# A change to a kernel

A Trainium2 kernel in Tile for eight cores. Each change is traced through the code before it is run; then its result is given, and at the end why.

## The inputs

From the reference program:

~~~python
kernel_name = 'mk_xattn_ffn_d2_seqx_r4_bf8dc0'
~~~

The reference program's inputs, by name, type and shape, before any split over the cores:

~~~text
x: bfloat16 [4, 1024, 256]
ctx_1024: bfloat16 [4, 64, 256]
L0_xattn_key_down: bfloat16 [8, 256, 64]
L0_xattn_query_down: bfloat16 [8, 256, 64]
L0_xattn_query_down_bias: bfloat16 [8, 1, 64]
L0_xattn_value_down: bfloat16 [8, 256, 64]
L0_xattn_value_up: bfloat16 [8, 64, 256]
L0_ffn_Wg: bfloat16 [256, 8]
L0_ffn_W1: bfloat16 [8, 256, 1024]
L0_ffn_b1: bfloat16 [8, 1024]
L0_ffn_W2: bfloat16 [8, 1024, 256]
L0_ffn_b2: bfloat16 [8, 256]
L0_ffn_Ws1: bfloat16 [256, 1024]
L0_ffn_bs1: bfloat16 [1024]
L0_ffn_Ws2: bfloat16 [1024, 256]
L0_ffn_bs2: bfloat16 [256]
L1_xattn_Wq: bfloat16 [256, 256]
L1_xattn_bq: bfloat16 [256]
L1_xattn_Wk: bfloat16 [256, 256]
L1_xattn_bk: bfloat16 [256]
L1_xattn_Wv: bfloat16 [256, 256]
L1_xattn_bv: bfloat16 [256]
L1_xattn_Wo: bfloat16 [256, 256]
L1_xattn_bo: bfloat16 [256]
L1_ffn_clip_x: bfloat16 [1]
L1_ffn_clip_down: bfloat16 [1]
L1_ffn_w_gate: bfloat16 [704, 256]
L1_ffn_w_up: bfloat16 [704, 256]
L1_ffn_w_down: bfloat16 [256, 704]
~~~

## The kernel

This version passes the check below.

~~~python
from concourse import mybir
import concourse.bass as bass
FP = mybir.dt.float32
BF = mybir.dt.bfloat16
HF = mybir.dt.float16
U32 = mybir.dt.uint32
ACT = mybir.ActivationFunctionType
ALU = mybir.AluOpType
AX = mybir.AxisListType
NB = 15
NS = 13
MAGIC = 12582912.0
def input_shard_spec():
    return {"x": (("core_a", "core_b"), "hbm", None), "ctx_1024": (("core_a", "core_b"), None, None)}
def kernel(tc, ins, outs):
    nc = tc.nc
    V, S, G, PE = nc.vector, nc.scalar, nc.gpsimd, nc.tensor
    out = outs[0]
    x, ctx = ins["x"], ins["ctx_1024"]
    GRP = [list(range(8))]
    ET = mybir.EngineType
    ORDER = {ET.PE, ET.Activation, ET.DVE, ET.Pool, ET.SP}
    with tc.sbuf_pool(name="cst", bufs=1) as C, tc.sbuf_pool(name="wk", bufs=2) as W, tc.sbuf_pool(name="we", bufs=4) as WE, \
            tc.psum_pool(name="pmm", bufs=4) as PM, tc.psum_pool(name="ptr", bufs=2) as PT, \
            tc.psum_pool(name="pac", bufs=1) as PA:
        state = {}
        with tc.manual_schedule(engines=ORDER):
            part1(tc, ins, C, W, WE, PM, PT, PA, state)
        part2(tc, out, C, W, PM, PT, GRP, ORDER, state)
def part1(tc, ins, C, W, WE, PM, PT, PA, state):
    ET = mybir.EngineType
    nc = tc.nc
    V, S, G, PE = nc.vector, nc.scalar, nc.gpsimd, nc.tensor
    x, ctx = ins["x"], ins["ctx_1024"]
    def mm_ps(nm):
        return PM.tile([128, 512], FP, name=nm, tag="mm")
    def load(eng, shape, src, name, dt=BF):
        t = C.tile(shape, dt, name=name)
        eng.dma_start(out=t[:], in_=src)
        return t
    xs = load(nc.sync, [128, 4, 256], x[0].rearrange("(t p) d -> p t d", p=128), "xs")
    cx = load(nc.scalar, [64, 256], ctx[0], "cx")
    kd = C.tile([128, 2, 8, 64], BF, name="kd")
    qd = C.tile([128, 2, 8, 64], BF, name="qd", tag="qo")
    vd = C.tile([128, 2, 8, 64], BF, name="vd")
    for nm, t, en in (("query_down", qd, nc.scalar), ("key_down", kd, nc.sync), ("value_down", vd, nc.sync)):
        for k in range(2):
            en.dma_start(out=t[:, k], in_=ins["L0_xattn_" + nm][:, k * 128:(k + 1) * 128, :].rearrange("h p a -> p h a"))
    S.preload_act_table_set("natural_log_exp_and_others")
    rows = C.tile([80, 128], BF, name="rows")
    nc.sync.dma_start(out=rows[0:4, :], in_=ins["L0_xattn_query_down_bias"].rearrange("h o a -> (h o a)").rearrange("(r c) -> r c", c=128))
    nc.sync.dma_start(out=rows[4:68, :], in_=ins["L0_ffn_b1"].rearrange("e (r c) -> (e r) c", c=128))
    nc.sync.dma_start(out=rows[68:76, :], in_=ins["L0_ffn_bs1"].rearrange("(r c) -> r c", c=128))
    nc.sync.dma_start(out=rows[76:78, :], in_=ins["L1_xattn_bq"].rearrange("(r c) -> r c", c=128))
    nc.sync.dma_start(out=rows[78:80, :], in_=ins["L1_xattn_bk"].rearrange("(r c) -> r c", c=128))
    vu = load(nc.sync, [128, 4, 256], ins["L0_xattn_value_up"].rearrange("h c t -> (h c) t").rearrange("(j p) t -> p j t", p=128), "vu")
    wg = load(nc.sync, [128, 2, 8], ins["L0_ffn_Wg"].rearrange("(k p) e -> p k e", p=128), "wg")
    w1s = load(nc.sync, [128, 2, 1024], ins["L0_ffn_Ws1"].rearrange("(k p) f -> p k f", p=128), "w1s")
    w2s = load(nc.sync, [128, 8, 256], ins["L0_ffn_Ws2"].rearrange("(k p) d -> p k d", p=128), "w2s")
    b1n = load(nc.sync, [8, 1024], ins["L0_ffn_b1"][:, :], "b1n")
    wa = C.tile([128, 4, 2, 256], BF, name="wa", tag="wx")
    for i, n in enumerate("qkvo"):
        nc.sync.dma_start(out=wa[:, i], in_=ins["L1_xattn_W" + n].rearrange("(k p) d -> p k d", p=128))
    b2x = C.tile([9, 256], BF, name="b2x")
    nc.sync.dma_start(out=b2x[0:8, :], in_=ins["L0_ffn_b2"][:, :])
    nc.sync.dma_start(out=b2x[8:9, :], in_=ins["L0_ffn_bs2"].rearrange("(o d) -> o d", o=1))
    bvo = C.tile([1, 2, 256], BF, name="bvo")
    nc.sync.dma_start(out=bvo[:, 0, :], in_=ins["L1_xattn_bv"].rearrange("(o d) -> o d", o=1))
    nc.sync.dma_start(out=bvo[:, 1, :], in_=ins["L1_xattn_bo"].rearrange("(o d) -> o d", o=1))
    wgu = C.tile([128, 2, 6, 256], BF, name="wgu")
    V.memset(wgu[:, :, 5, :], 0.0)
    for i, n in enumerate(("gate", "up")):
        nc.sync.dma_start(out=wgu[:, i, 0:5, :], in_=ins["L1_ffn_w_" + n][0:640].rearrange("(k p) d -> p k d", p=128))
        nc.sync.dma_start(out=wgu[0:64, i, 5, :], in_=ins["L1_ffn_w_" + n][640:704])
    wdn = load(nc.sync, [128, 2, 704], ins["L1_ffn_w_down"].rearrange("(k p) i -> p k i", p=128), "wdn")
    clip = C.tile([128, 2], BF, name="clip")
    nc.sync.dma_start(out=clip[:, 0:1], in_=ins["L1_ffn_clip_x"].rearrange("(o d) -> o d", o=1).to_broadcast([128, 1]))
    nc.sync.dma_start(out=clip[:, 1:2], in_=ins["L1_ffn_clip_down"].rearrange("(o d) -> o d", o=1).to_broadcast([128, 1]))
    idf = C.tile([128, 128], FP, name="idf")
    G.memset(idf[:], 1.0)
    G.affine_select(out=idf[:], in_=idf[:], pattern=[[-1, 128]], compare_op=ALU.is_equal, fill=0.0, base=0, channel_multiplier=1)
    wrm = C.tile([128, 512], BF, name="wrm")
    V.memset(wrm[:], 1.0)
    eps = C.tile([128, 1], FP, name="eps")
    V.memset(eps[:], 1e-5)
    onesr = C.tile([1, 128], BF, name="onesr")
    V.memset(onesr[:], 1.0)
    onesf = C.tile([1, 128], FP, name="onesf")
    V.memset(onesf[:], 1.0)
    mg = C.tile([128, 1], FP, name="mg")
    V.memset(mg[:], MAGIC)
    idb = C.tile([128, 128], BF, name="idb")
    V.tensor_copy(idb[:], idf[:])
    idh = C.tile([128, 128], HF, name="idh")
    V.tensor_copy(idh[:], idf[:])
    kb = C.tile([128, 4, 128], HF, name="kb")
    vb = C.tile([128, 4, 128], HF, name="vb")
    G.memset(kb[:], 0.0)
    G.memset(vb[:], 0.0)
    sel = C.tile([128, 1024], BF, name="sel")
    G.memset(sel[:], -1.0)
    G.affine_select(out=sel[:], in_=sel[:], pattern=[[1, 1024]], compare_op=ALU.is_ge, fill=0.0, base=0, channel_multiplier=-64)
    G.affine_select(out=sel[:], in_=sel[:], pattern=[[-1, 1024]], compare_op=ALU.is_ge, fill=0.0, base=63, channel_multiplier=64)
    sel0 = C.tile([16, 512], BF, name="sel0")
    G.tensor_tensor(out=sel0[:], in0=sel[0:16, 0:512], in1=sel[0:16, 512:1024], op=ALU.add)
    acc = [PA.tile([128, 2, 256], FP, name=f"acc{b}") for b in range(2)]
    def ra(t):
        return acc[t // 2][:, t % 2]
    def ln_stats(src, pr, nm):
        st = W.tile([128, 2, 6], FP, name=nm + "st", tag="lnst", bufs=4)
        mv = W.tile([128, 2, 2], FP, name=nm + "mv", tag="lnmv", bufs=4)
        for i in range(2):
            V.bn_stats(st[:, i], src(pr * 2 + i))
        for i in range(2):
            V.bn_aggr(mv[:, i], st[:, i])
        rs = W.tile([128, 2], FP, name=nm + "rs", tag="lnrs", bufs=4)
        S.activation(rs[:], mv[:, :, 1], ACT.Ln, bias=eps[:])
        S.activation(rs[:], rs[:], ACT.Exp, scale=-0.5)
        return mv, rs
    def ln_apply(src, dst, pr, mv, rs, nm, act=False):
        for i in range(2):
            t = pr * 2 + i
            if act:
                nb = W.tile([128, 1], FP, name=nm + "nb", tag="lnnb", bufs=4)
                G.tensor_scalar(out=nb[:], in0=mv[:, i, 0:1], scalar1=rs[:, i:i + 1], scalar2=-1.0, op0=ALU.mult, op1=ALU.mult)
                S.activation(dst[:, t], src(t), ACT.Identity, scale=rs[:, i:i + 1], bias=nb[:])
            else:
                V.tensor_scalar(out=dst[:, t], in0=src(t), scalar1=mv[:, i, 0:1], scalar2=rs[:, i:i + 1], op0=ALU.subtract, op1=ALU.mult)
    def transpose_pair(xn, xT, pr, nm, eng):
        p = PT.tile([128, 2, 2, 128], HF, name=nm + "p", tag="tr")
        for i in range(2):
            for k in range(2):
                PE.transpose(p[:, k, i], xn[:, pr * 2 + i, k * 128:(k + 1) * 128], idh[:])
        o = xT[:, :, pr * 256:(pr + 1) * 256].rearrange("p k (i c) -> p k i c", c=128)
        if eng is S:
            S.copy(o, p[:])
        else:
            V.tensor_copy(o, p[:])
    def warm(p, n):
        for i in range(n):
            PE.matmul(p, lhsT=wrm[:, 0:128], rhs=wrm[:, 0:256], start=True, stop=True)
    pw = mm_ps("pwarm")
    warm(pw[:, 0:256], 16)
    cT = C.tile([128, 2, 128], BF, name="cT")
    pc = PT.tile([128, 2, 64], BF, name="pc", tag="tr")
    for k in range(2):
        PE.transpose(pc[:, k], cx[:, k * 128:(k + 1) * 128], idb[0:64, 0:64])
    V.tensor_copy(cT[:, :, 0:64], pc[:])
    G.tensor_copy(cT[:, :, 64:128], cT[:, :, 0:64])
    xn0 = C.tile([128, 4, 256], HF, name="xn0", tag="xn")
    xT0 = C.tile([128, 2, 512], HF, name="xT0", tag="xT02")
    xsrc = lambda t: xs[:, t]
    lns = [ln_stats(xsrc, pr, "xn0") for pr in range(2)]
    for pr in range(2):
        ln_apply(xsrc, xn0, pr, *lns[pr], "xn0")
    for b in range(2):
        PE.matmul(acc[b][:].rearrange("p a b -> p (a b)"), lhsT=idb[:], rhs=xs[:, 2 * b:2 * b + 2].rearrange("p a b -> p (a b)"), start=True, stop=True)
    pk = mm_ps("pk")
    for j in range(4):
        for k in range(2):
            PE.matmul(pk[:, j * 64:(j + 1) * 64], lhsT=kd[:, k, 2 * j:2 * j + 2, :].rearrange("p h a -> p (h a)"), rhs=cT[:, k, 0:64], start=k == 0, stop=k == 1)
    warm(pw[:, 0:256], 12)
    transpose_pair(xn0, xT0, 0, "xT0", S)
    transpose_pair(xn0, xT0, 1, "xT0", V)
    S.copy(kb[0:64, :, 0:64], pk[0:64, 0:256].rearrange("p (j c) -> p j c", c=64))
    S.copy(kb[64:128, :, 64:128], pk[64:128, 0:256].rearrange("p (j c) -> p j c", c=64))
    pb = PT.tile([128, 80], BF, name="pb", tag="tr")
    PE.transpose(pb[:], rows[:], idb[0:80, 0:80])
    bc = C.tile([128, 80], FP, name="bc")
    V.tensor_copy(bc[:], pb[:])
    qT = C.tile([128, 4, 512], HF, name="qT", tag="qx")
    for j in range(4):
        p = mm_ps("pq")
        for k in range(2):
            PE.matmul(p[:], lhsT=qd[:, k, 2 * j:2 * j + 2, :].rearrange("p h a -> p (h a)"), rhs=xT0[:, k], start=k == 0, stop=k == 1)
        if j % 2:
            V.tensor_scalar(out=qT[:, j], in0=p[:], scalar1=bc[:, j:j + 1], scalar2=None, op0=ALU.add)
        else:
            S.activation(qT[:, j], p[:], ACT.Identity, bias=bc[:, j:j + 1])
    pvd = PT.tile([128, 4, 64], FP, name="pvd", tag="tr")
    for j in range(4):
        for k in range(2):
            PE.matmul(pvd[:, j], lhsT=vd[:, k, 2 * j:2 * j + 2, :].rearrange("p h a -> p (h a)"), rhs=cT[:, k, 0:64], start=k == 0, stop=k == 1)
    S.copy(vb[0:64, :, 0:64], pvd[0:64])
    S.copy(vb[64:128, :, 64:128], pvd[64:128])
    vv = C.tile([128, 4, 256], HF, name="vv")
    m16 = C.tile([128, 8, 64], BF, name="m16")
    m64 = C.tile([128, 8, 2, 16], BF, name="m64")
    iota8i = C.tile([128, 8], mybir.dt.int32, name="iota8i")
    iota8 = C.tile([128, 8], FP, name="iota8")
    pa, tl = {}, {}
    def stS(t):
        pa[t] = mm_ps("ps")
        for j in range(4):
            PE.matmul(pa[t][:, j * 128:(j + 1) * 128], lhsT=qT[:, j, t * 128:(t + 1) * 128], rhs=kb[:, j], start=True, stop=True)
    def stM(pr):
        mx = W.tile([128, 2, 8], FP, name="mx")
        for i in range(2):
            V.tensor_reduce(out=mx[:, i], in_=pa[pr * 2 + i][:].rearrange("p (h k) -> p h k", k=64), op=ALU.max, axis=AX.X)
        mhl = W.tile([128, 2, 16], HF, name="mhl")
        V.tensor_copy(mhl[:, :, 0:8], mx[:])
        V.tensor_tensor(out=mhl[:, :, 8:16], in0=mx[:], in1=mhl[:, :, 0:8], op=ALU.subtract)
        pm = PT.tile([16, 2, 128], HF, name="pm", tag="tr")
        p2 = PT.tile([128, 512], FP, name="ps2", tag="tr")
        if pr == 0:
            warm(p2[:, 0:256], 6)
        for i in range(2):
            PE.transpose(pm[:, i], mhl[:, i], idh[:])
        mT = W.tile([16, 2, 128], HF, name="mT")
        S.copy(mT[:], pm[:])
        for i in range(2):
            t = pr * 2 + i
            if i:
                p2 = PT.tile([128, 512], FP, name="ps2", tag="tr")
            PE.matmul(p2[:], lhsT=mT[:, i], rhs=sel0[:], start=True, stop=False)
            for j in range(4):
                PE.matmul(p2[:, j * 128:(j + 1) * 128], lhsT=qT[:, j, t * 128:(t + 1) * 128], rhs=kb[:, j], start=False, stop=j == 3)
            ex = W.tile([128, 512], HF, name="ex", bufs=3)
            S.activation(ex[:], p2[:], ACT.Exp)
            tl[t] = ex
    def stE(t):
        e = W.tile([128, 512], HF, name="e", bufs=3)
        V.tensor_tensor(out=e[:], in0=pa[t][:], in1=tl[t][:], op=ALU.mult)
        sm = W.tile([128, 8], FP, name="sm", bufs=4)
        V.tensor_reduce(out=sm[:], in_=e[:].rearrange("p (h k) -> p h k", k=64), op=ALU.add, axis=AX.X, apply_absolute_value=True)
        V.tensor_scalar(out=sm[:], in0=sm[:], scalar1=1.0, scalar2=None, op0=ALU.add)
        V.reciprocal(sm[:], sm[:])
        en = W.tile([128, 512], HF, name="en", bufs=3)
        (V if t == 3 else G).tensor_tensor(out=en[:].rearrange("p (h k) -> p h k", k=64), in0=e[:].rearrange("p (h k) -> p h k", k=64),
                        in1=sm[:].unsqueeze(2).to_broadcast([128, 8, 64]), op=ALU.mult)
        tl[t] = en
    eTs = {}
    def stTa(t):
        pt = PT.tile([128, 4, 128], HF, name="pt", tag="tr")
        for j in range(4):
            PE.transpose(pt[:, j], tl[t][:, j * 128:(j + 1) * 128], idh[:])
        eTs[t] = W.tile([128, 4, 128], HF, name="eT")
        S.copy(eTs[t][:], pt[:])
    def stTb(t):
        for j in range(4):
            PE.matmul(ra(t), lhsT=eTs[t][:, j], rhs=vv[:, j], start=False, stop=True, skip_group_check=True)
    def vup():
        for jj in range(2):
            p = PT.tile([128, 2, 256], FP, name="pvv", tag="tr")
            for j in range(2):
                PE.matmul(p[:, j], lhsT=vb[:, jj * 2 + j], rhs=vu[:, jj * 2 + j], start=True, stop=True)
            S.copy(vv[:, jj * 2:jj * 2 + 2], p[:])
    for t in range(4):
        stS(t)
    stM(0)
    stM(1)
    vup()
    stE(0)
    stE(1)
    stTa(0)
    stE(2)
    stTa(1)
    stTb(0)
    stE(3)
    stTa(2)
    stTb(1)
    l0 = ln_stats(ra, 0, "xn1")
    stTa(3)
    stTb(2)
    stTb(3)
    G.iota(iota8i[:], pattern=[[1, 8]], base=0, channel_multiplier=0)
    I32 = mybir.dt.int32
    U = C.tile([128, 128], HF, name="U")
    G.memset(U[:], 1.0)
    G.affine_select(out=U[:], in_=U[:], pattern=[[1, 128]], compare_op=ALU.is_ge, fill=0.0, base=-1, channel_multiplier=-1)
    SU = C.tile([8, 5, 8], HF, name="SU")
    G.memset(SU[:, 0], 1.0)
    G.memset(SU[:, 1:5], 128.0)
    G.affine_select(out=SU[:], in_=SU[:], pattern=[[0, 5], [1, 8]], compare_op=ALU.is_ge, fill=0.0, base=-1, channel_multiplier=-1)
    ii = C.tile([128, 160], I32, name="ii")
    c9 = C.tile([9, 512], HF, name="c9")
    G.memset(c9[:], 1.0)
    G.iota(ii[:, 0:128], pattern=[[1, 128]], base=1, channel_multiplier=0)
    G.iota(ii[:, 128:143], pattern=[[128, 15]], base=0, channel_multiplier=0)
    G.iota(ii[:, 143:158], pattern=[[1, 15]], base=0, channel_multiplier=0)
    G.iota(ii[:, 158:159], pattern=[[1, 1]], base=0, channel_multiplier=1)
    G.memset(m16[:], 1.0)
    G.affine_select(out=m16[:], in_=m16[:], pattern=[[-16, 8], [0, 64]], compare_op=ALU.is_ge, fill=0.0, base=0, channel_multiplier=1)
    G.affine_select(out=m16[:], in_=m16[:], pattern=[[16, 8], [0, 64]], compare_op=ALU.is_ge, fill=0.0, base=15, channel_multiplier=-1)
    G.memset(m64[:], 1.0)
    G.affine_select(out=m64[:], in_=m64[:], pattern=[[0, 8], [-64, 2], [0, 16]], compare_op=ALU.is_ge, fill=0.0, base=0, channel_multiplier=1)
    G.affine_select(out=m64[:], in_=m64[:], pattern=[[0, 8], [64, 2], [0, 16]], compare_op=ALU.is_ge, fill=0.0, base=63, channel_multiplier=-1)
    xn1 = C.tile([128, 4, 256], HF, name="xn1")
    xT1 = C.tile([128, 2, 512], HF, name="xT1")
    pw2 = mm_ps("pwarm2")
    warm(pw2[:, 0:256], 12)
    ln_apply(ra, xn1, 0, *l0, "xn1", act=True)
    transpose_pair(xn1, xT1, 0, "xT1", S)
    l1 = ln_stats(ra, 1, "xn1")
    ln_apply(ra, xn1, 1, *l1, "xn1")
    V.tensor_copy(iota8[:], iota8i[:])
    io1 = C.tile([128, 128], HF, name="io1")
    V.tensor_copy(io1[:], ii[:, 0:128])
    iof = C.tile([128, 30], FP, name="iof")
    V.tensor_copy(iof[:], ii[:, 128:158])
    pcol = C.tile([8, 1], HF, name="pcol")
    V.tensor_copy(pcol[:], ii[0:8, 158:159])
    waT = C.tile([128, 4, 2, 256], BF, name="waT")
    def prep_wa(i):
        p = PT.tile([128, 2, 256], BF, name="pwa", tag="tr")
        for ke in range(2):
            for kk in range(2):
                PE.transpose(p[:, kk, ke * 128:(ke + 1) * 128], wa[:, i, ke, kk * 128:(kk + 1) * 128], idb[:])
        S.copy(waT[:, i], p[:])
    transpose_pair(xn1, xT1, 1, "xT1", V)
    pl = PT.tile([128, 4, 8], FP, name="pl", tag="tr")
    for t in range(4):
        for k in range(2):
            PE.matmul(pl[:, t], lhsT=xT1[:, k, t * 128:(t + 1) * 128], rhs=wg[:, k], start=k == 0, stop=k == 1)
    lg = C.tile([128, 4, 8], FP, name="lg")
    V.tensor_copy(lg[:], pl[:])
    top = C.tile([128, 4, 8], FP, name="top")
    tix = C.tile([128, 4, 8], U32, name="tix")
    for t in range(4):
        V.max(top[:, t], lg[:, t])
    dv = C.tile([128, 4], FP, name="dv")
    V.tensor_tensor(out=dv[:], in0=top[:, :, 1], in1=top[:, :, 0], op=ALU.subtract)
    S.activation(dv[:], dv[:], ACT.Exp)
    for t in range(4):
        V.max_index(tix[:, t], top[:, t], lg[:, t])
    tif = C.tile([128, 4, 2], FP, name="tif")
    V.tensor_copy(tif[:], tix[:, :, 0:2])
    oh = C.tile([128, 2, 4, 8], FP, name="oh")
    M = C.tile([128, 4, 8], HF, name="M")
    for i in range(2):
        V.tensor_tensor(out=oh[:, i], in0=iota8[:].unsqueeze(1).to_broadcast([128, 4, 8]), in1=tif[:, :, i:i + 1].to_broadcast([128, 4, 8]), op=ALU.is_equal)
    V.tensor_tensor(out=M[:], in0=oh[:, 0], in1=oh[:, 1], op=ALU.add)
    nb1 = C.tile([8, 1], FP, name="nb1")
    nb = C.tile([8, 1], FP, name="nb")
    nbh = C.tile([8, 1], HF, name="nbh")
    nbB = C.tile([8, 128], HF, name="nbB")
    E = C.tile([8, NB], HF, name="E")
    wt2 = C.tile([128, 2, 4], FP, name="wt2")
    ebi = C.tile([1, NB + 1], mybir.dt.int32, name="ebi")
    bcol = C.tile([128, 8, NB], FP, name="bcol")
    vslot = C.tile([128, 4, NB], FP, name="vslot")
    wslt = C.tile([128, 4, NB], HF, name="wslt")
    cw = C.tile([128, 4, 8], HF, name="cw")
    def route1():
        pcn = PT.tile([8, 1], FP, name="pcn", tag="tr")
        for t in range(4):
            PE.matmul(pcn[:], lhsT=M[:, t], rhs=wrm[:, 0:1], start=t == 0, stop=t == 3)
        V.tensor_scalar(out=nb1[:], in0=pcn[:], scalar1=1.0 / 128.0, scalar2=127.0 / 128.0 - 0.498, op0=ALU.mult, op1=ALU.add)
        V.tensor_scalar(out=nb1[:], in0=nb1[:], scalar1=MAGIC, scalar2=None, op0=ALU.add)
        V.tensor_scalar(out=nb[:], in0=nb1[:], scalar1=-MAGIC, scalar2=None, op0=ALU.add)
        V.tensor_copy(nbh[:], nb[:])
        V.tensor_scalar(out=nbB[:], in0=wrm[0:8, 0:128], scalar1=nb[:], scalar2=None, op0=ALU.mult)
    def route2():
        psc = PT.tile([8, 1], FP, name="psc", tag="tr")
        PE.matmul(psc[:], lhsT=SU[:, 0], rhs=nbh[:], start=True, stop=True)
        st = C.tile([8, 1], FP, name="st8")
        V.tensor_copy(st[:], psc[:])
        V.tensor_tensor(out=nb1[:], in0=st[:], in1=nb[:], op=ALU.add)
        E1 = C.tile([8, NB], FP, name="E1")
        V.tensor_scalar(out=E1[:], in0=iof[0:8, 15:30], scalar1=st[:], scalar2=None, op0=ALU.is_ge)
        V.scalar_tensor_tensor(out=E[:], in0=iof[0:8, 15:30], scalar=nb1[:], in1=E1[:], op0=ALU.is_lt, op1=ALU.mult)
        peb = PT.tile([1, NB + 1], FP, name="peb", tag="tr")
        PE.matmul(peb[:, 0:NB], lhsT=pcol[:], rhs=E[:], start=True, stop=True)
        PE.matmul(peb[:, NB:NB + 1], lhsT=nbh[:], rhs=wrm[0:8, 0:1], start=True, stop=True)
        V.tensor_copy(ebi[:], peb[:])
    def route3():
        R = PT.tile([128, 4, 8], FP, name="R", tag="tr")
        PE.matmul(R[:].rearrange("p a b -> p (a b)"), lhsT=nbB[:], rhs=SU[:, 1:5].rearrange("p a b -> p (a b)"), start=True, stop=False)
        for t in range(4):
            for t2 in range(t):
                PE.matmul(R[:, t], lhsT=wrm[:, 0:128], rhs=M[:, t2], start=False, stop=False)
            PE.matmul(R[:, t], lhsT=U[:], rhs=M[:, t], start=False, stop=t == 3)
        T = C.tile([128, 2, 4, 8], FP, name="T")
        V.tensor_tensor(out=T[:], in0=oh[:], in1=R[:].unsqueeze(1).to_broadcast([128, 2, 4, 8]), op=ALU.mult)
        ps = C.tile([128, 8], FP, name="pslot")
        V.tensor_reduce(out=ps[:], in_=T[:].rearrange("p i t e -> p (i t) e"), op=ALU.add, axis=AX.X)
        D = C.tile([128, 8, NB], FP, name="D")
        V.tensor_tensor(out=D[:], in0=ps[:].unsqueeze(2).to_broadcast([128, 8, NB]), in1=iof[:, 0:15].unsqueeze(1).to_broadcast([128, 8, NB]), op=ALU.subtract)
        mk = C.tile([128, 8, NB], FP, name="mk")
        V.tensor_scalar(out=mk[:], in0=D[:], scalar1=0.0, scalar2=None, op0=ALU.is_ge)
        V.scalar_tensor_tensor(out=mk[:], in0=D[:], scalar=128.0, in1=mk[:], op0=ALU.is_lt, op1=ALU.mult)
        V.scalar_tensor_tensor(out=D[:], in0=D[:], scalar=1.0, in1=mk[:], op0=ALU.add, op1=ALU.mult)
        V.tensor_tensor(out=vslot[:], in0=D[:, 0:4], in1=D[:, 4:8], op=ALU.add)
        pbc = PT.tile([128, 8, NB], FP, name="pbc", tag="tr")
        for f in range(8):
            PE.matmul(pbc[:, f], lhsT=b1n[:, f * 128:(f + 1) * 128], rhs=E[:], start=True, stop=True)
        S.copy(bcol[:], pbc[:])
        return mk
    def route4(mk):
        den = C.tile([128, 4], FP, name="den")
        V.tensor_scalar(out=den[:], in0=dv[:], scalar1=1.0, scalar2=None, op0=ALU.add)
        V.reciprocal(wt2[:, 0], den[:])
        V.tensor_tensor(out=wt2[:, 1], in0=wt2[:, 0], in1=dv[:], op=ALU.mult)
        V.tensor_tensor(out=mk[:], in0=mk[:], in1=wt2[:].rearrange("p i t -> p (i t)").unsqueeze(2).to_broadcast([128, 8, NB]), op=ALU.mult)
        V.tensor_tensor(out=wslt[:], in0=mk[:, 0:4], in1=mk[:, 4:8], op=ALU.add)
        for i in range(2):
            V.tensor_tensor(out=oh[:, i], in0=oh[:, i], in1=wt2[:, i].unsqueeze(2).to_broadcast([128, 4, 8]), op=ALU.mult)
        V.tensor_tensor(out=cw[:], in0=oh[:, 0], in1=oh[:, 1], op=ALU.add)
    def prep_cw():
        pcw = PT.tile([8, 4, 128], HF, name="pcw", tag="tr")
        for t in range(4):
            PE.transpose(pcw[:, t], cw[:, t], idh[:])
        V.tensor_copy(c9[0:8, :], pcw[:].rearrange("p a b -> p (a b)"))
    def prep_b2():
        for t in range(4):
            PE.matmul(ra(t), lhsT=c9[:, t * 128:(t + 1) * 128], rhs=b2x[:], start=False, stop=True, skip_group_check=True)
    kk1 = C.tile([128, 2, 64], HF, name="kk1")
    kb1 = C.tile([128, 2, 512], HF, name="kb1")
    bq4 = C.tile([128, 2], FP, name="bq4")
    vb1 = C.tile([128, 8, 32], HF, name="vb1")
    def prep_k1():
        p = PT.tile([128, 2, 64], FP, name="pk1", tag="tr")
        for g in range(2):
            for k in range(2):
                PE.matmul(p[:, g], lhsT=waT[:, 1, k, g * 128:(g + 1) * 128], rhs=cT[:, k, 0:64], start=k == 0, stop=k == 1)
        for g in range(2):
            V.tensor_scalar(out=kk1[:, g], in0=p[:, g], scalar1=bc[:, 78 + g:79 + g], scalar2=None, op0=ALU.add)
            G.tensor_tensor(out=kb1[:, g].rearrange("p (h k) -> p h k", k=64), in0=m16[:], in1=kk1[:, g].unsqueeze(1).to_broadcast([128, 8, 64]), op=ALU.mult)
        V.tensor_scalar(out=bq4[:], in0=bc[:, 76:78], scalar1=0.25, scalar2=None, op0=ALU.mult)
    def prep_v1():
        pv = PT.tile([128, 256], FP, name="pv1", tag="tr")
        for k in range(2):
            PE.matmul(pv[:], lhsT=cT[:, k], rhs=waT[:, 2, k], start=k == 0, stop=False)
        PE.matmul(pv[:], lhsT=onesr[:], rhs=bvo[:, 0], start=False, stop=True)
        V.tensor_tensor(out=vb1[:], in0=pv[:].rearrange("p (j c) -> p j c", c=32), in1=m64[:].rearrange("p j h d -> p j (h d)"), op=ALU.mult)
    am = C.tile([128, 2, 6], FP, name="am")
    ami = C.tile([128, 2, 6], FP, name="ami")
    sgu = C.tile([128, 2, 6], FP, name="sgu")
    wq = C.tile([128, 2, 6, 256], BF, name="wq", tag="wq")
    wguT = C.tile([128, 2, 2, 768], BF, name="wguT")
    amd = C.tile([128, 2], FP, name="amd")
    amdi = C.tile([128, 2], FP, name="amdi")
    sd = C.tile([128, 2], FP, name="sd")
    wdq = C.tile([128, 2, 704], BF, name="wdq")
    wdT = C.tile([128, 6, 256], BF, name="wdT")
    sgc = C.tile([128, 2], FP, name="sgc")
    def prep_am(i, hf):
        r = slice(hf * 3, hf * 3 + 3)
        V.tensor_reduce(out=am[:, i, r], in_=wgu[:, i, r], op=ALU.max, axis=AX.X, apply_absolute_value=True)
    def prep_am2():
        V.tensor_scalar(out=am[:], in0=am[:], scalar1=1e-30, scalar2=None, op0=ALU.max)
        V.reciprocal(ami[:], am[:])
        V.tensor_scalar(out=ami[:], in0=ami[:], scalar1=127.0, scalar2=None, op0=ALU.mult)
        V.tensor_scalar(out=sgu[:], in0=am[:], scalar1=1.0 / 127.0, scalar2=None, op0=ALU.mult)
    def prep_wq(i, r2):
        wr = W.tile([128, 2, 256], FP, name="wr")
        for r in range(2):
            S.activation(wr[:, r], wgu[:, i, r2 * 2 + r], ACT.Identity, scale=ami[:, i, r2 * 2 + r:r2 * 2 + r + 1], bias=mg[:])
        G.tensor_scalar(out=wq[:, i, r2 * 2:r2 * 2 + 2], in0=wr[:], scalar1=-MAGIC, scalar2=None, op0=ALU.add)
    def prep_wguT(i, r3):
        p = PT.tile([128, 2, 3, 128], BF, name="pwq", tag="tr")
        for rr in range(3):
            for k in range(2):
                PE.transpose(p[:, k, rr], wq[:, i, r3 * 3 + rr, k * 128:(k + 1) * 128], idb[:])
        V.tensor_copy(wguT[:, i, :, r3 * 384:(r3 + 1) * 384], p[:].rearrange("p k r c -> p k (r c)"))
    def prep_amd():
        V.tensor_reduce(out=amd[:], in_=wdn[:], op=ALU.max, axis=AX.X, apply_absolute_value=True)
        V.reciprocal(amdi[:], amd[:])
        V.tensor_scalar(out=amdi[:], in0=amdi[:], scalar1=127.0, scalar2=None, op0=ALU.mult)
        V.tensor_scalar(out=sd[:], in0=amd[:], scalar1=1.0 / 127.0, scalar2=None, op0=ALU.mult)
    def prep_wdq(k):
        wdr = W.tile([128, 704], FP, name="wdr", bufs=1)
        S.activation(wdr[:], wdn[:, k], ACT.Identity, scale=amdi[:, k:k + 1], bias=mg[:])
        V.tensor_scalar(out=wdq[:, k], in0=wdr[:], scalar1=-MAGIC, scalar2=sd[:, k:k + 1], op0=ALU.add, op1=ALU.mult)
    def prep_wdT(r3):
        p = PT.tile([128, 3, 256], BF, name="pwd", tag="tr")
        for rr in range(3):
            r = r3 * 3 + rr
            n = 128 if r < 5 else 64
            for k in range(2):
                PE.transpose(p[0:n, rr, k * 128:(k + 1) * 128], wdq[:, k, r * 128:r * 128 + n], idb[:])
        if r3 == 0:
            V.tensor_copy(wdT[:, 0:3], p[:])
        else:
            V.tensor_copy(wdT[:, 3:5], p[:, 0:2])
            V.tensor_copy(wdT[0:64, 5], p[0:64, 2])
    def prep_sgc():
        S.activation(sgc[:], clip[:], ACT.Exp, scale=-1.0)
        V.tensor_scalar(out=sgc[:], in0=sgc[:], scalar1=1.0, scalar2=127.0, op0=ALU.add, op1=ALU.mult)
        V.reciprocal(sgc[:], sgc[:])
    at = {}
    def put(n, fn, *a):
        at.setdefault(n, []).append((fn, a))
    put(1, prep_cw)
    put(2, prep_b2)
    for i in range(4):
        put(2 + i // 2, prep_wa, i)
    put(4, prep_k1)
    put(4, prep_v1)
    for i in range(4):
        put(0 + i, prep_am, i // 2, i % 2)
    put(3, prep_am2)
    for i in range(6):
        put(4 + i, prep_wq, i // 3, i % 3)
    put(5, prep_amd)
    put(7, prep_wdq, 0)
    put(8, prep_wdq, 1)
    put(9, prep_wdT, 0)
    put(10, prep_wdT, 1)
    for i in range(4):
        put((9, 10, 11, 12)[i], prep_wguT, i // 2, i % 2)
    put(10, prep_sgc)
    w1, w2, oneh, xb, ohT, wcol, hb, yb = ({} for _ in range(8))
    def load_block(b):
        eb = nc.sync.value_load(ebi[0:1, b:b + 1], min_val=0, max_val=7)
        w1[b] = WE.tile([128, 2, 1024], BF, name="w1")
        w2[b] = WE.tile([128, 8, 256], BF, name="w2")
        nc.sync.dma_start(out=w1[b][:], in_=ins["L0_ffn_W1"][bass.ds(eb, 1)].rearrange("o (k p) f -> p (o k) f", p=128))
        nc.sync.dma_start(out=w2[b][:], in_=ins["L0_ffn_W2"][bass.ds(eb, 1)].rearrange("o (k p) d -> p (o k) d", p=128))
    def onehot(b):
        oneh[b] = W.tile([128, 4, 128], HF, name="oneh", bufs=3)
        for t in range(4):
            V.tensor_scalar(out=oneh[b][:, t], in0=io1[:], scalar1=vslot[:, t, b:b + 1], scalar2=None, op0=ALU.is_equal)
    def gather(b):
        p = mm_ps("pxg")
        for k in range(2):
            for t in range(4):
                PE.matmul(p[:, k * 128:(k + 1) * 128], lhsT=xn1[:, t, k * 128:(k + 1) * 128], rhs=oneh[b][:, t], start=t == 0, stop=t == 3)
        xb[b] = W.tile([128, 2, 128], HF, name="xb")
        V.tensor_copy(xb[b][:], p[:, 0:256].rearrange("p (k c) -> p k c", c=128))
        pw_ = PT.tile([128, 1], FP, name="pws", tag="tr")
        for t in range(4):
            PE.matmul(pw_[:], lhsT=oneh[b][:, t], rhs=wslt[:, t, b:b + 1], start=t == 0, stop=t == 3)
        wcol[b] = W.tile([128, 1], FP, name="wcol", bufs=4)
        V.tensor_copy(wcol[b][:], pw_[:])
        p = PT.tile([128, 4, 128], HF, name="poh", tag="tr")
        for t in range(4):
            PE.transpose(p[:, t], oneh[b][:, t], idh[:])
        ohT[b] = W.tile([128, 4, 128], HF, name="ohT", bufs=4)
        V.tensor_copy(ohT[b][:], p[:])
    def up_block(b):
        hb[b] = W.tile([128, 8, 128], HF, name="hb", bufs=3)
        for fh in range(2):
            p = mm_ps("phb")
            for f4 in range(4):
                f = fh * 4 + f4
                for k in range(2):
                    PE.matmul(p[:, f4 * 128:(f4 + 1) * 128], lhsT=w1[b][:, k, f * 128:(f + 1) * 128], rhs=xb[b][:, k], start=k == 0, stop=k == 1)
            for f4 in range(4):
                f = fh * 4 + f4
                if fh == 0:
                    S.activation(hb[b][:, f], p[:, f4 * 128:(f4 + 1) * 128], ACT.Relu, bias=bcol[:, f, b:b + 1])
                else:
                    V.tensor_scalar(out=hb[b][:, f], in0=p[:, f4 * 128:(f4 + 1) * 128], scalar1=bcol[:, f, b:b + 1], scalar2=0.0, op0=ALU.add, op1=ALU.max)
    def down_block(b):
        p = mm_ps("pyb")
        for f in range(8):
            PE.matmul(p[:, 0:256], lhsT=hb[b][:, f], rhs=w2[b][:, f], start=f == 0, stop=f == 7)
        yb[b] = W.tile([128, 256], HF, name="yb", bufs=3)
        S.activation(yb[b][:], p[:, 0:256], ACT.Identity, scale=wcol[b][:])
    def scatter(b):
        for t in range(4):
            PE.matmul(ra(t), lhsT=ohT[b][:, t], rhs=yb[b][:], start=False, stop=True, skip_group_check=True)
    h8 = C.tile([128, 8, 512], HF, name="h8", tag="big")
    mk = None
    for f in range(8):
        p = mm_ps("ph")
        for k in range(2):
            PE.matmul(p[:], lhsT=w1s[:, k, f * 128:(f + 1) * 128], rhs=xT1[:, k], start=k == 0, stop=k == 1)
        S.activation(h8[:, f], p[:], ACT.Relu, bias=bc[:, 68 + f:69 + f])
        if f == 2:
            route1()
        if f == 4:
            route2()
            for b in range(4):
                load_block(b)
        if f == 6:
            mk = route3()
    for f in range(8):
        for t in range(4):
            PE.matmul(ra(t), lhsT=h8[:, f, t * 128:(t + 1) * 128], rhs=w2s[:, f], start=False, stop=True, skip_group_check=True)
        if f == 1:
            onehot(0)
            route4(mk)
            onehot(1)
        if f == 5:
            gather(0)
    def step(b):
        if b < NS:
            up_block(b)
        if b + 1 < NS:
            gather(b + 1)
            if b + 2 < NS:
                onehot(b + 2)
        if 0 <= b - 1 < NS:
            down_block(b - 1)
        if 0 <= b - 2 < NS:
            scatter(b - 2)
        if 3 <= b - 1 + 4 < NS and b >= 1:
            load_block(b + 3)
        for fn, a in at.get(b, []):
            fn(*a)
    for b in range(NS + 2):
        step(b)
    used = nc.values_load(ebi[0:1, NB:NB + 1], engines=[ET.PE, ET.Activation, ET.DVE, ET.SP, ET.Pool], min_val=8, max_val=NB)
    with tc.If(used > NS):
        for b in range(NS, NB):
            load_block(b)
        for b in range(NS, NB):
            onehot(b)
            gather(b)
            up_block(b)
            down_block(b)
            scatter(b)
    xn2 = C.tile([128, 4, 256], HF, name="xn2", tag="xn")
    xT2 = C.tile([128, 2, 512], HF, name="xT2", tag="xT02")
    q1 = C.tile([128, 2, 512], HF, name="q1")
    mT1 = C.tile([128, 512], BF, name="mT1")
    G.memset(mT1[:], 0.0)
    pex = C.tile([128, 8, 512], HF, name="pex", tag="ph")
    oT = C.tile([128, 2, 512], HF, name="oT", tag="qo")
    l2 = {}
    def stA():
        for h in range(2):
            l2[h] = ln_stats(ra, h, "xn2")
        pw3 = mm_ps("pwarm3")
        warm(pw3[:, 0:256], 18)
        for h in range(2):
            ln_apply(ra, xn2, h, *l2[h], "xn2", act=h == 0)
        transpose_pair(xn2, xT2, 0, "xT2", S)
        transpose_pair(xn2, xT2, 1, "xT2", V)
        for g in range(2):
            p = mm_ps("pq1")
            warm(p[:, 0:256], 3)
            for k in range(2):
                PE.matmul(p[:], lhsT=waT[:, 0, k, g * 128:(g + 1) * 128], rhs=xT2[:, k], start=k == 0, stop=k == 1)
            if g == 0:
                S.activation(q1[:, 0], p[:], ACT.Identity, bias=bq4[:, 0:1], scale=0.25)
            else:
                V.tensor_scalar(out=q1[:, 1], in0=p[:], scalar1=0.25, scalar2=bq4[:, 1:2], op0=ALU.mult, op1=ALU.add)
    mx1 = {}
    def stB(t):
        ts = slice(t * 128, t * 128 + 128)
        mx1[t] = W.tile([128, 16], BF, name="mx1", bufs=4)
        for g in range(2):
            p = mm_ps("ps1")
            warm(p[:, 0:256], 2)
            PE.matmul(p[:], lhsT=q1[:, g, ts], rhs=kb1[:, g], start=True, stop=True)
            V.tensor_reduce(out=mx1[t][:, g * 8:(g + 1) * 8], in_=p[:].rearrange("p (h k) -> p h k", k=64), op=ALU.max, axis=AX.X)
    def stBt(t):
        pmt = PT.tile([16, 128], BF, name="pmt", tag="tr")
        PE.transpose(pmt[:], mx1[t][:], idb[:])
        S.copy(mT1[0:16, t * 128:(t + 1) * 128], pmt[:])
    def stC(h):
        hs_ = slice(h * 256, h * 256 + 256)
        for jp in range(4):
            p = PT.tile([128, 512], FP, name="pst", tag="tr")
            for jj in range(2):
                j = jp * 2 + jj
                o = p[:, jj * 256:(jj + 1) * 256]
                PE.matmul(o, lhsT=kb1[:, j // 4, (j % 4) * 128:(j % 4 + 1) * 128], rhs=q1[:, j // 4, hs_], start=True, stop=False)
                PE.matmul(o, lhsT=sel[:, j * 128:(j + 1) * 128], rhs=mT1[:, hs_], start=False, stop=True)
            S.activation(pex[:, jp * 2:jp * 2 + 2, hs_], p[:].rearrange("p (a b) -> p a b", b=256), ACT.Exp)
    def stD(h):
        hs_ = slice(h * 256, h * 256 + 256)
        pz = mm_ps("pz")
        po = mm_ps("pov")
        for g in range(2):
            gs = slice(g * 256, g * 256 + 256)
            for jj in range(4):
                r = slice(jj * 32, jj * 32 + 32)
                PE.matmul(pz[r, gs], lhsT=m64[:, 0].rearrange("p h d -> p (h d)"), rhs=pex[:, g * 4 + jj, hs_], start=True, stop=True, tile_position=(0, jj * 32))
            for jj in range(4):
                r = slice(jj * 32, jj * 32 + 32)
                PE.matmul(po[r, gs], lhsT=vb1[:, g * 4 + jj], rhs=pex[:, g * 4 + jj, hs_], start=True, stop=True, tile_position=(0, jj * 32))
        zi = W.tile([128, 512], FP, name="zi", tag="f32", bufs=4)
        S.activation(zi[:], pz[:], ACT.Ln)
        S.activation(zi[:], zi[:], ACT.Exp, scale=-1.0)
        V.tensor_tensor(out=oT[:, :, hs_], in0=po[:].rearrange("p (a b) -> p a b", b=256), in1=zi[:].rearrange("p (a b) -> p a b", b=256), op=ALU.mult)
    def stW(h):
        for t in (2 * h, 2 * h + 1):
            for k in range(2):
                PE.matmul(ra(t), lhsT=oT[:, k, t * 128:(t + 1) * 128], rhs=waT[:, 3, k], start=False, stop=True, skip_group_check=True)
            PE.matmul(ra(t), lhsT=onesr[:], rhs=bvo[:, 1], start=False, stop=True, skip_group_check=True)
    stA()
    stB(0)
    stB(1)
    stBt(0)
    stB(2)
    stBt(1)
    stB(3)
    stC(0)
    stBt(2)
    stBt(3)
    stD(0)
    stC(1)
    stW(0)
    xn3 = C.tile([128, 4, 256], FP, name="xn3", tag="wx")
    ax = C.tile([128, 2], FP, name="ax")
    def ln3(pr):
        l3 = ln_stats(ra, pr, "xn3")
        ln_apply(ra, xn3, pr, *l3, "xn3", act=pr == 0)
        V.tensor_reduce(out=ax[:, pr:pr + 1], in_=xn3[:, 2 * pr:2 * pr + 2].rearrange("p a b -> p (a b)"), op=ALU.max, axis=AX.X, apply_absolute_value=True)
    stD(1)
    ln3(0)
    stW(1)
    ln3(1)
    S.preload_act_table_set("silu_and_others")
    state.update(locals())
def part2(tc, out, C, W, PM, PT, GRP, ORDER, state):
    nc = tc.nc
    V, S, G, PE = nc.vector, nc.scalar, nc.gpsimd, nc.tensor
    idf, onesf, mg, acc, xn3, ax, sgc, sgu, wguT, wdT, ra, mm_ps, warm = (state[k] for k in "idf onesf mg acc xn3 ax sgc sgu wguT wdT ra mm_ps warm".split())
    def exchange(am_ap, nm):
        m1 = C.tile([128, 1], FP, name=nm + "m1")
        V.tensor_reduce(out=m1[:], in_=am_ap, op=ALU.max, axis=AX.X)
        ev = C.tile([128, 8, 1], FP, name=nm + "ev")
        with tc.collective(replica_groups=GRP, shared_outs=[ev[:]], sems=1) as cc:
            cc.remote_dma_broadcast_einops(ev[:], m1[:], remote_sem=cc.sems[0], repeat="R p f -> S p R f")
            cc.wait_inc(cc.sems[0], 16, acquire=[ev[:]])
        return ev
    def global_max(ev, nm):
        m2 = C.tile([128, 1], FP, name=nm + "m2")
        V.tensor_reduce(out=m2[:], in_=ev[:].rearrange("p r f -> p (r f)"), op=ALU.max, axis=AX.X)
        p = PT.tile([1, 128], FP, name=nm + "p", tag="tr")
        PE.transpose(p[:], m2[:], idf[:])
        m3 = C.tile([1, 1], FP, name=nm + "m3")
        V.tensor_reduce(out=m3[:], in_=p[:], op=ALU.max, axis=AX.X)
        p2 = PT.tile([128, 1], FP, name=nm + "p2", tag="tr")
        PE.matmul(p2[:], lhsT=onesf[:], rhs=m3[:], start=True, stop=True)
        return p2
    ev = exchange(ax[:], "gx")
    with tc.manual_schedule(engines=ORDER):
        x3 = C.tile([128, 4, 256], FP, name="x3", tag="qx")
        px = []
        for k in range(2):
            p = mm_ps("px3")
            for t in range(4):
                PE.transpose(p[:, t * 128:(t + 1) * 128], xn3[:, t, k * 128:(k + 1) * 128], idf[:])
            px.append(p)
        S.copy(x3[:, 0:2], acc[0][:])
        pw4 = mm_ps("pwarm4")
        warm(pw4[:, 0:256], 16)
        pg = global_max(ev, "gx")
        sx = C.tile([128, 1], FP, name="sx")
        V.tensor_tensor(out=sx[:], in0=pg[:], in1=sgc[:, 0:1], op=ALU.mult)
        isx = C.tile([128, 1], FP, name="isx")
        V.reciprocal(isx[:], sx[:])
        xq = C.tile([128, 2, 512], BF, name="xq")
        sgx = C.tile([128, 12], FP, name="sgx")
        for k in range(2):
            xr = W.tile([128, 512], FP, name="xr", tag="f32", bufs=4)
            if k == 0:
                S.activation(xr[:], px[k][:], ACT.Identity, scale=isx[:], bias=mg[:])
            else:
                V.tensor_scalar(out=xr[:], in0=px[k][:], scalar1=isx[:], scalar2=MAGIC, op0=ALU.mult, op1=ALU.add)
            xc = W.tile([128, 512], BF, name="xc")
            V.tensor_scalar(out=xc[:], in0=xr[:], scalar1=MAGIC + 127.0, scalar2=-MAGIC, op0=ALU.min, op1=ALU.add)
            V.tensor_scalar(out=xq[:, k], in0=xc[:], scalar1=-128.0, scalar2=None, op0=ALU.max)
            if k == 0:
                V.tensor_scalar(out=sgx[:], in0=sgu[:].rearrange("p a b -> p (a b)"), scalar1=sx[:], scalar2=None, op0=ALU.mult)
        hh = C.tile([128, 6, 512], FP, name="hh", tag="ph")
        ah = C.tile([128, 6], FP, name="ah")
        V.memset(ah[:], 0.0)
        def absmax(r):
            n = 128 if r < 5 else 64
            V.tensor_reduce(out=ah[0:n, r:r + 1], in_=hh[0:n, r], op=ALU.max, axis=AX.X, apply_absolute_value=True)
        prev = None
        for r in (5, 0, 1, 2, 3, 4):
            n = 128 if r < 5 else 64
            pgt = mm_ps("pgt")
            if r == 5:
                warm(pgt[:, 0:256], 8)
            pup = mm_ps("pup")
            for k in range(2):
                PE.matmul(pgt[0:n], lhsT=wguT[:, 0, k, r * 128:r * 128 + n], rhs=xq[:, k], start=k == 0, stop=k == 1)
            for k in range(2):
                PE.matmul(pup[0:n], lhsT=wguT[:, 1, k, r * 128:r * 128 + n], rhs=xq[:, k], start=k == 0, stop=k == 1)
            sl = W.tile([128, 512], FP, name="sl", tag="f32", bufs=4)
            S.activation(sl[0:n], pgt[0:n], ACT.Silu, scale=sgx[0:n, r:r + 1])
            V.scalar_tensor_tensor(out=hh[0:n, r], in0=pup[0:n], scalar=sgx[0:n, 6 + r:7 + r], in1=sl[0:n], op0=ALU.mult, op1=ALU.mult)
            if prev is not None:
                absmax(prev)
            prev = r
        absmax(prev)
        S.copy(x3[:, 2:4], acc[1][:])
    ev2 = exchange(ah[:], "gh")
    with tc.manual_schedule(engines=ORDER):
        pw5 = mm_ps("pwarm5")
        warm(pw5[:, 0:256], 16)
        ph2 = global_max(ev2, "gh")
        sh = C.tile([128, 1], FP, name="sh")
        V.tensor_tensor(out=sh[:], in0=ph2[:], in1=sgc[:, 1:2], op=ALU.mult)
        ish = C.tile([128, 1], FP, name="ish")
        V.reciprocal(ish[:], sh[:])
        hq = C.tile([128, 6, 512], BF, name="hq", tag="wq")
        hcs = []
        def clamp(n, r, hc):
            V.tensor_scalar(out=hq[0:n, r], in0=hc[0:n], scalar1=-128.0, scalar2=None, op0=ALU.max)
        for r in range(6):
            n = 128 if r < 5 else 64
            hr = W.tile([128, 512], FP, name="hr", tag="f32", bufs=4)
            if r in (2, 4):
                G.tensor_scalar(out=hr[0:n], in0=hh[0:n, r], scalar1=ish[0:n], scalar2=mg[0:n], op0=ALU.mult, op1=ALU.add)
            else:
                S.activation(hr[0:n], hh[0:n, r], ACT.Identity, scale=ish[0:n], bias=mg[0:n])
            hc = W.tile([128, 512], BF, name="hc", bufs=3)
            V.tensor_scalar(out=hc[0:n], in0=hr[0:n], scalar1=MAGIC + 127.0, scalar2=-MAGIC, op0=ALU.min, op1=ALU.add)
            hcs.append((n, r, hc))
            if r:
                clamp(*hcs[r - 1])
        clamp(*hcs[5])
        pd = [mm_ps("pd") for t in range(4)]
        for r in range(5):
            n = 128 if r < 5 else 64
            for t in range(4):
                PE.matmul(pd[t][:, 0:256], lhsT=hq[0:n, r, t * 128:(t + 1) * 128], rhs=wdT[0:n, r], start=r == 0, stop=False)
        y = C.tile([128, 4, 256], BF, name="y")
        for t in range(4):
            PE.matmul(pd[t][:, 0:256], lhsT=hq[0:64, 5, t * 128:(t + 1) * 128], rhs=wdT[0:64, 5], start=False, stop=True)
            V.scalar_tensor_tensor(out=y[:, t], in0=pd[t][:, 0:256], scalar=sh[:], in1=x3[:, t], op0=ALU.mult, op1=ALU.add)
    every = C.tile([128, 2, 8, 512], BF, name="every", tag="big")
    of = out.rearrange("b s d -> (b s) d").rearrange("(r h t p) d -> h r p t d", r=8, h=2, p=128)
    for h in range(2):
        with tc.collective(replica_groups=GRP, shared_outs=[every[:, h]], sems=1) as cc:
            cc.remote_dma_broadcast_einops(every[:, h], y[:, 2 * h:2 * h + 2].rearrange("p t d -> p (t d)"), remote_sem=cc.sems[0], repeat="R p f -> S p R f")
            cc.wait_inc(cc.sems[0], 16, acquire=[every[:, h]])
        for r in range(8):
            (nc.sync if r % 2 == 0 else nc.scalar).dma_start(out=of[h, r], in_=every[:, h, r].rearrange("p (t d) -> p t d", d=256))
~~~

## The check

Each version is built for the chip and then run in the instruction-level simulator with its race detector on. The run must end, and the outputs must be finite and agree with the reference within bounds. A version can fail by a data race, a semaphore race, a deadlock, NaN or inf, wrong values, a read of memory that it has not written, or a refusal by the build. The simulator fills memory that was never written with NaN and refuses most reads of bytes that still belong to an earlier tile. Tile gives a tile its slot at its first write; tiles of one tag take their slots in the order in which the code first writes them, while other ready work may be reordered; a deadlock over slots is found when the kernel is built.

## Change 1, to the kernel above

~~~diff
--- before.py
+++ after.py
@@ -121,9 +121,10 @@
         for i in range(2):
             t = pr * 2 + i
             if act:
-                nb = W.tile([128, 1], FP, name=nm + "nb", tag="lnnb", bufs=4)
-                G.tensor_scalar(out=nb[:], in0=mv[:, i, 0:1], scalar1=rs[:, i:i + 1], scalar2=-1.0, op0=ALU.mult, op1=ALU.mult)
-                S.activation(dst[:, t], src(t), ACT.Identity, scale=rs[:, i:i + 1], bias=nb[:])
+                if i == 0:
+                    nb = W.tile([128, 2], FP, name=nm + "nb", tag="lnnb", bufs=4)
+                    V.scalar_tensor_tensor(out=nb[:], in0=mv[:, :, 0], scalar=-1.0, in1=rs[:], op0=ALU.mult, op1=ALU.mult)
+                S.activation(dst[:, t], src(t), ACT.Identity, scale=rs[:, i:i + 1], bias=nb[:, i:i + 1])
             else:
                 V.tensor_scalar(out=dst[:, t], in0=src(t), scalar1=mv[:, i, 0:1], scalar2=rs[:, i:i + 1], op0=ALU.subtract, op1=ALU.mult)
     def transpose_pair(xn, xT, pr, nm, eng):
@@ -218,17 +219,24 @@
             ex = W.tile([128, 512], HF, name="ex", bufs=3)
             S.activation(ex[:], p2[:], ACT.Exp)
             tl[t] = ex
-    def stE(t):
-        e = W.tile([128, 512], HF, name="e", bufs=3)
-        V.tensor_tensor(out=e[:], in0=pa[t][:], in1=tl[t][:], op=ALU.mult)
-        sm = W.tile([128, 8], FP, name="sm", bufs=4)
-        V.tensor_reduce(out=sm[:], in_=e[:].rearrange("p (h k) -> p h k", k=64), op=ALU.add, axis=AX.X, apply_absolute_value=True)
+    def stE(pr):
+        es = []
+        sm = W.tile([128, 2, 8], FP, name="sm")
+        for i in range(2):
+            t = pr * 2 + i
+            e = W.tile([128, 512], HF, name="e", bufs=4)
+            V.tensor_tensor(out=e[:], in0=pa[t][:], in1=tl[t][:], op=ALU.mult)
+            es.append(e)
+        for i in range(2):
+            V.tensor_reduce(out=sm[:, i], in_=es[i][:].rearrange("p (h k) -> p h k", k=64), op=ALU.add, axis=AX.X, apply_absolute_value=True)
         V.tensor_scalar(out=sm[:], in0=sm[:], scalar1=1.0, scalar2=None, op0=ALU.add)
         V.reciprocal(sm[:], sm[:])
-        en = W.tile([128, 512], HF, name="en", bufs=3)
-        (V if t == 3 else G).tensor_tensor(out=en[:].rearrange("p (h k) -> p h k", k=64), in0=e[:].rearrange("p (h k) -> p h k", k=64),
-                        in1=sm[:].unsqueeze(2).to_broadcast([128, 8, 64]), op=ALU.mult)
-        tl[t] = en
+        for i in range(2):
+            t = pr * 2 + i
+            en = W.tile([128, 512], HF, name="en", bufs=4)
+            (V if t == 3 else G).tensor_tensor(out=en[:].rearrange("p (h k) -> p h k", k=64), in0=es[i][:].rearrange("p (h k) -> p h k", k=64),
+                            in1=sm[:, i].unsqueeze(2).to_broadcast([128, 8, 64]), op=ALU.mult)
+            tl[t] = en
     eTs = {}
     def stTa(t):
         pt = PT.tile([128, 4, 128], HF, name="pt", tag="tr")
@@ -250,19 +258,19 @@
     stM(0)
     stM(1)
     vup()
+    pw6 = mm_ps("pwarm6")
+    warm(pw6[:, 0:256], 6)
     stE(0)
+    stTa(0)
+    stTa(1)
     stE(1)
-    stTa(0)
-    stE(2)
-    stTa(1)
     stTb(0)
-    stE(3)
+    stTb(1)
+    stTa(3)
     stTa(2)
-    stTb(1)
     l0 = ln_stats(ra, 0, "xn1")
-    stTa(3)
+    stTb(3)
     stTb(2)
-    stTb(3)
     G.iota(iota8i[:], pattern=[[1, 8]], base=0, channel_multiplier=0)
     I32 = mybir.dt.int32
     U = C.tile([128, 128], HF, name="U")
@@ -290,8 +298,9 @@
     pw2 = mm_ps("pwarm2")
     warm(pw2[:, 0:256], 12)
     ln_apply(ra, xn1, 0, *l0, "xn1", act=True)
+    l1 = ln_stats(ra, 1, "xn1")
     transpose_pair(xn1, xT1, 0, "xT1", S)
-    l1 = ln_stats(ra, 1, "xn1")
+    warm(pw2[:, 0:256], 8)
     ln_apply(ra, xn1, 1, *l1, "xn1")
     V.tensor_copy(iota8[:], iota8i[:])
     io1 = C.tile([128, 128], HF, name="io1")
@@ -730,7 +739,7 @@
             px.append(p)
         S.copy(x3[:, 0:2], acc[0][:])
         pw4 = mm_ps("pwarm4")
-        warm(pw4[:, 0:256], 16)
+        warm(pw4[:, 0:256], 5)
         pg = global_max(ev, "gx")
         sx = C.tile([128, 1], FP, name="sx")
         V.tensor_tensor(out=sx[:], in0=pg[:], in1=sgc[:, 0:1], op=ALU.mult)
@@ -777,7 +786,7 @@
     ev2 = exchange(ah[:], "gh")
     with tc.manual_schedule(engines=ORDER):
         pw5 = mm_ps("pwarm5")
-        warm(pw5[:, 0:256], 16)
+        warm(pw5[:, 0:256], 14)
         ph2 = global_max(ev2, "gh")
         sh = C.tile([128, 1], FP, name="sh")
         V.tensor_tensor(out=sh[:], in0=ph2[:], in1=sgc[:, 1:2], op=ALU.mult)
~~~

### Trace

1. Hunks in order.
- `ln_apply`: the bias tile (tag `lnnb`, 4 slots) becomes [128, 2], written once per pair on VectorE instead of twice on GpSimd.
- `stE` works on a pair: `e` and `en` go from 3 to 4 slots, and `sm` becomes [128, 2, 8] with 2 slots.
- Call order: a new PSUM tile `pwarm6` (tag `mm`, 4 slots) with 6 matmuls; `stTa`, `stTb` and `stE` are reordered, with 3 before 2.
- `l1` statistics move ahead of `transpose_pair(xn1, xT1, 0, ...)`; 8 more warm matmuls go to `pw2`.
- Warm counts on `pw4` and `pw5` fall: 16 to 5, and 16 to 14.

2. Bias tile. `if i == 0:` creates `nb`, and trip i=1 reads `nb[:, 1:2]` of the same tile. The operands `mv[:, :, 0]` and `rs[:]` are both [128, 2] fp32 in SBUF starting at partition 0, so the two-input VectorE form has equal start quadrants. Value: (mean * -1) * rs, the old product. `rs` comes from ScalarE in `ln_stats` and Tile tracks that dependency. On the `act=False` path `nb` is never named. Legal, with the same values.

3. `stE(0)`. t=0: `e0 = pa[0]*tl[0]`; t=1: `e1 = pa[1]*tl[1]`. The reduces then fill `sm[:, 0]` and `sm[:, 1]`, so all 16 columns are written before the in-place add and reciprocal. `sm[:, i]` is [128, 8], unsqueezed and broadcast to [128, 8, 64], matching the `es[i]` view. `tl[t]` is replaced by `en` only after `ex` was read. `stE(1)` uses t=2 and 3, with t=3 on VectorE. GpSimd touches only SBUF. The reduce output stays fp32. `e`, `en` and `sm` are written 4, 4 and 2 times in 4, 4 and 2 slots, so no slot is reused.

4. Can `pwarm6` get a bank? The `mm` order is pwarm (slot 0), pk (1), pq (2, 3, 0, 1), ps (2, 3, 0, 1). All four slots are taken by `pa[0..3]` ahead of `warm(pw6[:, 0:256], 6)`. The first matmul needs `pa[0]` released, and its last reader is `V.tensor_tensor(out=e[:], in0=pa[t][:], ...)` in `stE(0)`, coded after the warm-up. The question is whether that instruction depends on anything PE does later. It needs `ex0`, from `p2` of t=0, whose matmuls are in `stM(0)`. The VectorE work ahead of it is `stM(1)`, fed by PE transposes and matmuls already issued. No cycle.

5. ScalarE within that chain: `ex` has `bufs=3`, so the Exp of t=3 waits for `ex0`, freed by the same `e0` multiply. Then `pvv` of jj=1 needs the `tr` slot freed by that Exp. The sequence is `e0` multiply, Exp of t=3, second `pvv`, `pw6`. Every arrow leads forward. The kernel already waits this way for a reader coded later: `stM(1)` precedes `stE(0)`, yet its fourth `ex` needs `ex0` freed. The release comes with semaphores, so the PE write is ordered after VectorE has read that bank.

6. Reordered transposes. `eT` has 2 slots; first writes are eT0, eT1, eT3, eT2. eT3 needs eT0 freed by `stTb(0)`, and eT2 needs eT1 freed by `stTb(1)`. Both come earlier on PE than `stTa(3)` and `stTa(2)`. The `tr` tiles `pt` alternate over two slots, each freed by a ScalarE copy coded earlier. `stTa(0)` and `stTa(1)` need `en0` and `en1` from GpSimd, which wait on VectorE only. `stTa(3)` needs the VectorE `en3`, coded ahead of it. No loop through PE.

7. Accumulation. `stTb(1)` and the rest write `ra(t)` with `start=False`. The identity matmul into `acc[b]` with `start=True` covered the whole bank, so the bits are set on all columns. The Trainium skill's PSUM page says a matmul without `first_mm` adds where the bit is set; swapping t=2 and t=3 touches disjoint columns and starts no new group. Sums unchanged.

8. `l1` earlier. `ln_stats(ra, 1, ...)` reads `acc[1]` after `stTb(3)` and `stTb(2)`, both coded before it. VectorE reading `acc[1]` against PE in the same bank is held apart by Tile. `mv` and `rs` of `l0` and `l1` sit in different slots of 4. On ScalarE the Ln of `l1` now precedes the copy of pair 0, and waits only on VectorE. The extra warm on `pw2` rewrites a tile that no engine reads; no later `mm` tile is first written before it. No fault.

9. Space, in bytes per partition with 32-byte padding.
- `cst`: loads and constants through `sel0` 43904; through `xT1` 62688; through `M` 67968; routing tiles 70752; through `vb1` 73600; quantised weights through `sgc` 92096; `big` 16384 gives 108480; `q1`, `mT1`, `ph` give 123840; `ax`, the exchange tiles, `xq`, `y` and small tiles give 128448.
- `wk`: small tiles through `mhl` 896, `mT` 1024, `ex` 3072, `e` 4096, `sm` 128, `en` 4096, `eT` 2048, `wr` 4096, `wdr` 2816, `oneh` 3072, `xb` 1024, `wcol` 128, `ohT` 4096, `hb` 6144, `yb` 1536, `mx1` 128, `f32` 8192, `xc` 2048, `hc` 3072: 51712.
- `we`: 4 * (4096 + 4096) = 32768.
- Total 212928; the growth is exactly 2048.

10. The Trainium skill's SBUF page gives 224 KiB less 16 KiB of descriptor scratch, about 208 KiB, which is 212992. The sum fits with 64 bytes left. A further fixed reservation above 64 bytes would refuse the build; none is visible in the printed lines, and the page's figure is approximate. This stays an open risk, not a finding. PSUM stays at 4+2+2 = 8 banks.

11. Warm counts in part 2. `pw4` and `pw5` are never read, so fewer matmuls alter timing only. `pwarm4` takes the third of four `mm` slots beside two `px3` tiles; still fine.

12. Weighing. No race, lost initialisation or changed value was found. The riskiest new access is the first `pw6` matmul into the bank of `pa[0]`; it is closed by the `stE(0)` multiply, which reads `pa[0]` and depends on no later PE work. The remaining doubt is the 64-byte margin in SBUF, which would appear as a build refusal. The forecast is a pass, with that refusal as the main alternative.

Verdict before the run: it passes the check (chance of passing: 70 in 100).

### Result

The version was refused by the build.

~~~text
ValueError: Not enough space for pool "we" with 32 kb per partition, max_allocated=0 in MemoryType.SB. There was 31.90625 kb per partition left
Pool allocated at kernel.py:28
~~~

## Why change 1 failed

Another version passed the same check. Against the failing version:

~~~diff
--- before.py
+++ after.py
@@ -40,9 +40,9 @@
         return t
     xs = load(nc.sync, [128, 4, 256], x[0].rearrange("(t p) d -> p t d", p=128), "xs")
     cx = load(nc.scalar, [64, 256], ctx[0], "cx")
-    kd = C.tile([128, 2, 8, 64], BF, name="kd")
+    kd = C.tile([128, 2, 8, 64], BF, name="kd", tag="kx")
     qd = C.tile([128, 2, 8, 64], BF, name="qd", tag="qo")
-    vd = C.tile([128, 2, 8, 64], BF, name="vd")
+    vd = C.tile([128, 2, 8, 64], BF, name="vd", tag="vy")
     for nm, t, en in (("query_down", qd, nc.scalar), ("key_down", kd, nc.sync), ("value_down", vd, nc.sync)):
         for k in range(2):
             en.dma_start(out=t[:, k], in_=ins["L0_xattn_" + nm][:, k * 128:(k + 1) * 128, :].rearrange("h p a -> p h a"))
@@ -745,7 +745,7 @@
         V.tensor_tensor(out=sx[:], in0=pg[:], in1=sgc[:, 0:1], op=ALU.mult)
         isx = C.tile([128, 1], FP, name="isx")
         V.reciprocal(isx[:], sx[:])
-        xq = C.tile([128, 2, 512], BF, name="xq")
+        xq = C.tile([128, 2, 512], BF, name="xq", tag="kx")
         sgx = C.tile([128, 12], FP, name="sgx")
         for k in range(2):
             xr = W.tile([128, 512], FP, name="xr", tag="f32", bufs=4)
@@ -814,7 +814,7 @@
             n = 128 if r < 5 else 64
             for t in range(4):
                 PE.matmul(pd[t][:, 0:256], lhsT=hq[0:n, r, t * 128:(t + 1) * 128], rhs=wdT[0:n, r], start=r == 0, stop=False)
-        y = C.tile([128, 4, 256], BF, name="y")
+        y = C.tile([128, 4, 256], BF, name="y", tag="vy")
         for t in range(4):
             PE.matmul(pd[t][:, 0:256], lhsT=hq[0:64, 5, t * 128:(t + 1) * 128], rhs=wdT[0:64, 5], start=False, stop=True)
             V.scalar_tensor_tensor(out=y[:, t], in0=pd[t][:, 0:256], scalar=sh[:], in1=x3[:, t], op0=ALU.mult, op1=ALU.add)
~~~

The message reports SBUF space. Pool `we` has two tags, `w1` and `w2`, of 4096 bytes each in 4 slots: 32768 bytes per partition. The build had 31.90625 KiB, or 32672 bytes, so the request is 96 bytes too large.

The growth comes from `e = W.tile([128, 512], HF, name="e", bufs=4)` and the same edit to `en`. One more 1024-byte slot each makes 2048 bytes. `sm` stays at 128 bytes (4 × 32 before, 2 × 64 now) and `nb` still pads to 32 bytes a slot. Without that growth 34720 bytes would have been left, so the passing kernel was protected by a spare of 1952 bytes, and 2048 exceeds it by 96.

The repair gives `kd` and `xq` the tag `kx`, and `vd` and `y` the tag `vy`. In the `bufs=1` pool each pair now holds one 2048-byte slot instead of two, which returns 4096 bytes and by this count leaves 4000 spare. It cures the shortage: `kd` and `vd` are last read by the `pk` and `pvd` matmuls, long before `xq` and `y` are first written. Either pair alone would have covered 96 bytes (not run).

The rule, that the pools must fit, comes from the message.

On a chip. The build refuses this version, so no program exists and nothing reaches a chip.

The trace in hindsight. Step 10 went wrong: "The sum fits with 64 bytes left." Step 9's sums recount correctly: `cst` 128448, `wk` 51712, `we` 32768, total 212928, growth 2048. The ceiling was the unchecked assumption. Step 10 took the Trainium skill's "≈208 KiB usable" as exactly 212992 bytes.

The message implies less: 180160 bytes for `cst` and `wk` plus 32672 left is 212832, which is 160 below 212992. What holds those 160 bytes is not printed; likely a small fixed reservation.

Step 10 did say that a reservation above 64 bytes would refuse the build, and step 12 made that the main alternative, so the fault was named but ranked too low. The code showed beforehand that 2048 bytes were added to pools totalling 210880. Against a limit given only approximately, a 64-byte remainder supports no forecast of a fit, and 70 was too high.

The ordering steps 4 to 6 and 8 show no error against the code, but this build does not test them.

To carry over. When a change adds buffer slots to a kernel whose pools already nearly fill SBUF, sum the pools in bytes and treat a remainder of some tens of bytes under the approximate 208 KiB as a likely refusal, since 160 bytes of that figure were not available here.
